# A change to a kernel

A Trainium2 kernel in raw Bass. Each change is traced through the code before it is run; then its result is given, and at the end why.

## The inputs

The reference program's inputs, by name, type and shape:

~~~text
x: float32 [2, 512, 1024]
ctx_4096: float32 [2, 1024, 1024]
L0_attn_attn_qkvw: float32 [1024, 3072]
L0_attn_attn_qkvb: float32 [3072]
L0_attn_attn_ow: float32 [1024, 1024]
L0_attn_attn_ob: float32 [1024]
L0_xattn_x1_scale: float32 [1]
L0_xattn_x1_zp: float32 [1]
L0_xattn_x2_scale: float32 [1]
L0_xattn_x2_zp: float32 [1]
L0_ffn_W_base: float32 [1024, 1024]
L0_ffn_b_base: float32 [1024]
L0_ffn_W_router: float32 [8, 1024]
L0_ffn_A: float32 [8, 16, 1024]
L0_ffn_B: float32 [8, 1024, 16]
~~~

## The kernel

This version passes the check below. Parts that the changes do not touch are left out, as marked.

~~~python
import concourse.bass as bass
from concourse import mybir
from concourse.alu_op_type import AluOpType as ALU
from contextlib import ExitStack
def decoder_layer(nc, xT, x, wqkv, qkvb, ow, ob, ctx_in, scales, wbT, bb, art, bt, out):
    f32, f32r, bf16, u32 = mybir.dt.float32, mybir.dt.float32r, mybir.dt.bfloat16, mybir.dt.uint32
    ACT = mybir.ActivationFunctionType
    AX = mybir.AxisListType.X
    P = 128
    H = x.shape[1]
    TOK = x.shape[0]
    NB = ctx_in.shape[0]
    S = TOK // NB
    KT = H // P
    HD = 32
    HPG = P // HD
    G = H // P
    QT = S // P
    NS = HPG * QT
    UNITS = G * NB
# ... lines 21 to 28 left out
    PACK_HI2, PACK_LO, SHIFT = HD, 2 * HD, 3 * HD
    NT = TOK // P
    PACK_INC = 6 * 16
    FIRST = KT - 1
    es = ExitStack()
    with es:
        KB = 1024
        base = 16512
        def at(name, off, shape, dt):
            return nc.alloc_sbuf_tensor_at(name, shape, dt, offset=base + int(off * KB))
        big_hi = at("big_hi", 0, [P, KT, H], f32r)
        big_lo = at("big_lo", 32, [P, KT, H], f32r)
        big_raw = at("big_raw", 32, [P, KT, H], f32)
# ... lines 42 to 48 left out
        qp = at("qp", 108, [P, 2, HPG, S], f32r)
# ... lines 50 to 60 left out
        m_row = at("m_row", 190.75, [NS, 2, P], f32r)
        bias = at("bias", 191.875, [P, G, 3], f32)
        c_raw = at("c_raw", 192, [P, H], f32)
        ob_sb = at("ob_sb", 200, [P, H], f32)
        c_q = at("c_q", 204, [P, H], bf16)
        m_col = at("m_col", 206, [P, NS], f32)
        sc = at("sc", 206.0625, [P, 12], f32)
        consts = at("consts", 206.125, [P, 4], f32)
        onesb = at("onesb", 206.15625, [P, P], bf16)
        iota = at("iota", 206.40625, [P, NE], f32)
        st = at("st", 206.4375, [P, 2, 2, 6], f32)
        mv = at("mv", 191.78125, [P, 3, 4], f32)
        kcol = at("kcol", 206.5625, [P, 2], f32)
        rt = at("rt", 206.59375, [P, 40], f32)
# ... lines 75 to 88 stand in the diff
        c1_sum = at("c1_sum", 191.75, [P, 2], f32)
        x2T = at("x2T", 64, [P, KT, P], f32)
        x2T_hi = [at(f"x2T_hi{q}", 68 + 4 * q, [P, KT, P], f32r) for q in range(2)]
        x2T_lo = [at(f"x2T_lo{q}", off, [P, KT, P], f32r) for q, off in enumerate((76, 104))]
        art_sb = at("art_sb", 108, [P, KT, ER + NE], f32)
        bt_hi = at("bt_hi", 112.25, [P, H], f32r)
        bt_lo = at("bt_lo", 116.25, [P, H], f32r)
# ... lines 96 to 99 left out
        bt_raw = at("bt_raw", 100, [P, H], f32)
        xb = at("xb", 180, [P, 2, H], f32)
        x2s = at("x2s", 192, [P, 2, H], f32)
        bb_sb = at("bb_sb", 200, [P, H], f32)
        banks = [es.enter_context(nc.psum_tensor(f"bank{i}", [P, 512], f32)) for i in range(8)]
        PROJ0, PROJ1, ST0, CTX = 0, 1, 4, 6
        MAX = (2, 3, 7)
        def rows_bank(s):
# ... lines 108 to 123 stand in the diff
        max_mm rowmax m_mm m_hi_ok m_ok shift_in st_mm exp_ok sum_ok pv_mm r_ok r_mm r_row_ok r_out r_in ctx_ok
        ctx_out const_ok idb_ok ctxq_in ctxq_1 ctxq_2 ctxq_ok c2_out ow_hi ow_lo wb_in const_w
        cs_mm corr_ok sc_ok
        cx_pool cx_hi_ok cx_lo_ok cx_split cx7_hi cx7_lo xr_ok a_half a_mm r1_half r1_ok st1 mv1 ve1 rstd1 nm1 x1_ok qp1 qp2 c1_ok tr_mm c1T_ok
# ... lines 128 to 131 left out
        sem = {n: es.enter_context(nc.semaphore(n)) for n in names}
        big_in = [[es.enter_context(nc.semaphore(f"big_in{b}_{k}")) for k in range(KT)] for b in range(NB)]
        c2_in = [es.enter_context(nc.semaphore(f"c2_in{b}")) for b in range(NB)]
        wv_in = es.enter_context(nc.semaphore("wv_in"))
        by_parity = {n: [es.enter_context(nc.semaphore(f"{n}_{q}")) for q in range(2)]
# ... lines 137 to 152 left out
            return s < UNITS, 1 <= s <= UNITS, s >= 2
        def divides(s):
# ... lines 155 to 160 stand in the diff
        def bank(i, lo=0, hi=512):
            return banks[i][:, lo:hi]
        @block.sync
        def _(sp):
            def load_x(b, k):
                sp.dma_start(big_raw[:, k, b * S:(b + 1) * S], xT[k * P:(k + 1) * P, b * S:(b + 1) * S]).then_inc(big_in[b][k], 16)
            wq_v = wqkv.rearrange("g p a k c -> g p (a k c)")
            for k in range(KT):
                sp.dma_start(w_raw[:, 0:2, k], wqkv[0, :, 0:2, k]).then_inc(big_in[0][k], 16)
# ... lines 170 to 177 left out
            def pack(s, par, j, which):
                rows = slice(j * HD, (j + 1) * HD)
                if which == "q":
                    parts = ((qp, 0, q_hi), (qp, PACK_HI2, q_lo), (qp, PACK_LO, q_hi))
                else:
                    parts = ((kp, 0, k_hi), (kp, PACK_HI2, k_hi), (kp, PACK_LO, k_lo))
                if not isinstance(s, int) or s >= 2:
                    sp.wait_ge(sem["st_mm"], NS * (s - 2) + QT * (j + 1))
                for dst, row, src in parts:
# ... lines 187 to 197 stand in the diff
            def store_recip(u):
                wait_alone(sp, sem["r_row_ok"], u + 1)
                if not isinstance(u, int) or u >= 1:
                    wait_alone(sp, sem["r_in"], 16 * HPG * u)
                sp.dma_start(r_d, r_row[:, :]).then_inc(sem["r_out"], 16)
            def spread_recip(u):
                wait_alone(sp, sem["r_out"], 16 * (u + 1))
                if not isinstance(u, int) or u >= 1:
                    wait_alone(sp, sem["ctx_ok"], u)
                for j in range(HPG):
                    sp.dma_start(r_all[j * HD:(j + 1) * HD, :], r_heads[j:j + 1, :].to_broadcast([HD, S])).then_inc(sem["r_in"], 16)
# ... lines 209 to 213 left out
            def step(s, par, g):
                proj, maxima, finish = stages(s)
# ... lines 216 to 220 left out
                def load_w():
                    if begin:
                        sp.wait_ge(sem["wq_lo"], KT)
                    wait_alone(sp, sem["w_split"], 3 * (g + 1) - 1 + FIRST)
# ... lines 225 to 232 stand in the diff
                    store_recip(s - 2)
                if proj:
                    wait_alone(sp, sem["lo_ok"], 2 * s + 1)
# ... lines 236 to 241 stand in the diff
                    if begin:
# ... lines 243 to 247 left out
                    if 2 not in early:
# ... lines 249 to 254 stand in the diff
                        pack(s, par, 3, "q")
# ... lines 256 to 261 left out
                if isinstance(s, int) and s == 1:
                    sp.dma_start(ob_sb[:, :], ob.rearrange("(a n) -> a n", a=1).to_broadcast([P, H])).then_inc(sem["const_w"], 16)
# ... lines 264 to 267 left out
            with sp.Fori(2, G - 1) as g:
                step(2 * g, 0, g)
# ... lines 270 to 282 stand in the diff
                    sp.wait_ge(sem["r1_ok"], n - 1)
                sp.dma_start(xres[:, q, :], x[n * P:(n + 1) * P, :]).then_inc(by_parity["xr_in"][q], 16)
            def store_x2(n):
                sp.wait_ge(sem["x2_ok"], n + 1)
                sp.dma_start(x2_d[n * P:(n + 1) * P, :], qtmp[:, n % 2, :]).then_inc(by_parity["x2_out"][n % 2], 16)
            def load_x2(n, par):
# ... lines 289 to 291 left out
                if isinstance(n, int):
                    sp.wait_ge(by_parity["x2_out"][par], 16 * (n // 2 + 1))
                sp.dma_start(x2s[:, par, :], x2_d[bass.ds(n * P, P), :]).then_inc(by_parity["x2_in"][par], 16)
# ... lines 295 to 317 stand in the diff
            load_residual(3)
            sp.wait_ge(sem["ctx_out"], 16 * (UNITS - 1))
            load_tile(4)
            sp.wait_ge(sem["a_mm"], 2)
            load_c2(1)
            load_tile(5)
            load_residual(4)
            for k in range(KT):
                sp.dma_start(wb_raw[:, k], wbT[k * P:(k + 1) * P, 0:S]).then_inc(sem["wb_in"], 16)
# ... lines 327 to 335 left out
            load_residual(7)
            store_x2(3)
            sp.wait_ge(sem["xr_ok"], NT)
            sp.dma_start(bb_sb[:, :], bb.rearrange("(a n) -> a n", a=1).to_broadcast([P, H])).then_inc(sem["bt_in"], 16)
            store_x2(4)
            sp.wait_ge(sem["cx_split"], NT // 2)
# ... lines 342 to 349 stand in the diff
            load_x2(3, 1)
# ... lines 351 to 353 left out
            for q in range(2):
                sp.wait_ge(by_parity["x2_out"][q], 16 * NT // 2)
            with sp.Fori(2, NT // 2) as i:
# ... lines 357 to 361 left out
            for half, done in ((1, "o_second"), (0, "o_first")):
                cols = slice(half * 512, (half + 1) * 512)
                sp.wait_ge(sem[done], 1)
                sp.dma_start(out[(NB * S - P):NB * S, cols], r3[:, 1, cols]).then_inc(by_parity["o_out"][1], 16)
            for q in range(2):
                sp.wait_ge(by_parity["o_out"][q], 16 * NT // 2 + 16 * q)
        @block.tensor
        def _(pe):
            def split_mm(dst, lhs, rhs, k, last_k, first=None):
                for n, (a, b) in enumerate(((0, 0), (0, 1), (1, 0))):
# ... lines 372 to 377 stand in the diff
                        pe.wait_ge(sem["cx_lo_ok"], n + 1)
                    else:
                        pe.wait_ge(sem["cx_split"], n + 1 - NT // 2)
                    if n == 1:
                        pe.wait_ge(sem["v_ok"], UNITS)
                    elif n == 2:
                        pe.wait_ge(sem["ctx_ok"], UNITS - 1)
                    elif n == 3:
                        pe.wait_ge(sem["r1_ok"], 1)
                    elif n >= 4:
                        pe.wait_ge(sem["r1_ok"], n - 2 if n == 4 else n - 1)
# ... lines 389 to 395 stand in the diff
                if n == 0:
                    pe.wait_ge(sem["ow_lo"], h * KT + k + 1)
                if k == KT - 1 and n < NT // 2:
                    pe.wait_ge(sem["cx7_lo"], n + 1)
                home = n if n < 2 else 2 + n % 2
                mm = split_mm(bank(out_banks[n][h]), (cx_hi[home][:, k, :], cx_lo[home][:, k, :]),
# ... lines 402 to 404 left out
            def step(s, par, g):
                proj, maxima, finish = stages(s)
# ... lines 407 to 427 left out
                            pe.wait_ge(sem["w_split"], k + 1)
                        elif k == 0:
                            pe.wait_ge(sem["w_split"], FIRST + 2)
                    elif k == 0:
                        pe.wait_ge(sem["w_split"], 3 * g + piece + FIRST)
# ... lines 433 to 447 left out
                def score(n):
# ... lines 449 to 459 stand in the diff
                    if proj:
# ... lines 461 to 463 left out
                    nc.tensor.transpose(banks[rows_bank(s)][0:NS, 0:P], m_col[:, :], ident[:, :]).then_inc(sem["m_mm"], 1)
# ... lines 465 to 471 left out
                def score_t(n):
                    j, t = n // QT, n % QT
                    if n == 0:
                        pe.wait_ge(sem["shift_in"], 32 * (s - 1))
                        if isinstance(s, int) and s == 2:
                            pe.wait_ge(sem["plus_ok"], 1)
                            pe.wait_ge(sem["vT_ok"], 2)
                    if n >= 2:
                        pe.wait_ge(sem["exp_ok"], NS * (s - 2) + n - 1)
                    nc.tensor.matmul(bank(ST0 + n % 2), kp[0:SHIFT + 2, par, j, t * P:(t + 1) * P],
                                     qp[0:SHIFT + 2, par, j, :], start=True, stop=True).then_inc(sem["st_mm"], 1)
                def context():
# ... lines 484 to 490 stand in the diff
                        pe.wait_ge(sem["exp_ok"], NS * (s - 1) - QT + t + 1)
                        for j in range(HPG):
                            mm = nc.tensor.matmul(banks[context_bank(s - 2)][j * HD:(j + 1) * HD, :], v_nat[:, par, t, j * HD:(j + 1) * HD],
# ... lines 494 to 521 stand in the diff
                early = isinstance(s, int) and 1 <= s <= 2
# ... lines 523 to 530 left out
                if first:
                    for k in range(KT):
                        project(k)
                        project(KT + k)
# ... lines 535 to 541 stand in the diff
                    if proj and q % 2 == 0:
                        project(q // 2)
                    if maxima and done < NS and q == score_slot(done, second):
                        score(done)
# ... lines 546 to 553 stand in the diff
                    context()
# ... lines 555 to 694 left out
        def _(act):
# ... lines 696 to 704 left out
            nc.scalar.activation(w_hi[:, 2].rearrange("p k c -> p (k c)"), w_raw[:, 2].rearrange("p k c -> p (k c)"), ACT.Identity).then_inc(sem["wv_hi"], 1)
            def step(s, par, g):
                proj, maxima, finish = stages(s)
                prev = not isinstance(s, int) or s >= 1
                def exp_scores(i):
                    j, t = i // QT, i % QT
                    act.wait_ge(sem["st_mm"], NS * (s - 2) + i + 1)
                    if i == 0 and (not isinstance(s, int) or s >= 3):
                        act.wait_ge(sem["pv_mm"], s - 2)
# ... lines 714 to 725 stand in the diff
                    if isinstance(s, int) and s == 0 and q in (16, 33):
# ... lines 727 to 735 left out
                if proj:
# ... lines 737 to 741 left out
                    nc.scalar.activation(vT[:, :], bank(ST0 if isinstance(s, int) and s <= 1 else PROJ1), ACT.Identity,
                                         bias=bias[:, bass.ds(g, 1), 2:3].rearrange("p a b -> p (a b)")).then_inc(sem["vT_ok"], 1)
# ... lines 744 to 747 left out
            with act.Fori(2, G - 1) as g:
                step(2 * g, 0, g)
                step(2 * g + 1, 1, g)
            step(UNITS - 2, 0, G - 1)
            step(UNITS - 1, 1, G - 1)
            step(UNITS, 0, G)
            step(UNITS + 1, 1, G)
            def split_cx(n):
# ... lines 756 to 768 stand in the diff
                if n == 0:
                    act.wait_ge(sem["ctx_out"], 16 * (UNITS - 1))
# ... lines 771 to 774 left out
                nc.scalar.activation(c1[:, :], quant[:, :], ACT.Identity, bias=consts[:, 3:4], accum_out=c1_sum[:, n % 2:n % 2 + 1]).then_inc(sem["c1_ok"], 1)
# ... lines 776 to 780 left out
            def scale_product(m):
# ... lines 782 to 785 left out
                for h in range(2):
                    last = nc.scalar.activation(qtmp[:, m % 2, h * 512:(h + 1) * 512], bank(product_banks[h]), ACT.Identity,
                                                scale=sc[:, 5:6], bias=kcol[:, 1:2])
                last.then_inc(sem["t_ok"], 1)
            def normalise_x2(m):
                act.wait_ge(sem["nm2"], m + 1)
                nc.scalar.activation(qtmp[:, m % 2, :], x1s[m % 4][:, :], ACT.Identity, scale=mv[:, 1 + m % 2, 2:3], bias=mv[:, 1 + m % 2, 3:4]).then_inc(sem["x2_ok"], 1)
            def round_wb(h, k):
                cols = slice(h * 512, (h + 1) * 512)
                if h == 0:
                    act.wait_ge(sem["wb_in"], 16 * KT)
# ... lines 797 to 803 stand in the diff
                act.wait_ge(sem["xt_mm"], n + 1)
# ... lines 805 to 807 left out
                for h in range(2):
                    mm = nc.scalar.activation(x2T[:, 4 * h:4 * h + 4, :].rearrange("p k c -> p (k c)"), bank(into[h]), ACT.Copy)
                mm.then_inc(sem["xt_ok"], 1)
            def exp_logits(n):
                act.wait_ge(sem["rv3"], n + 1)
                nc.scalar.activation(rt[:, 8:16], rt[:, 0:8], ACT.Exp, bias=rt[:, 16:17]).then_inc(sem["re_ok"], 1)
# ... lines 814 to 887 left out
        def _(pool):
# ... lines 889 to 896 left out
                nc.gpsimd.tensor_tensor(w_lo[:, piece], w_raw[:, piece], w_hi[:, piece].bitcast(f32), ALU.subtract).then_inc(sem["w_split"], 1)
# ... lines 898 to 901 left out
                nc.gpsimd.tensor_tensor(w_lo[:, 1, k], w_raw[:, 1, k], w_hi[:, 1, k].bitcast(f32), ALU.subtract).then_inc(sem["w_split"], 1)
# ... lines 903 to 914 left out
            nc.gpsimd.tensor_tensor(w_lo[:, 2], w_raw[:, 2], w_hi[:, 2].bitcast(f32), ALU.subtract).then_inc(sem["w_split"], 1)
            pool.wait_ge(sem["w_split"], FIRST + 2)
            nc.gpsimd.memset(kp[SHIFT:SHIFT + 2, :, :, :].bitcast(f32), 1.0).then_inc(sem["plus_ok"], 1)
            pool.wait_ge(sem["plus_ok"], 1)
            def step(s, par, g):
                proj, maxima, finish = stages(s)
# ... lines 921 to 924 left out
                if proj:
                    wait_alone(pool, sem["ctxq_in"], 16 * (s + 1))
                    if isinstance(s, int) and s == 0:
                        pool.wait_ge(sem["sc_ok"], 3)
                    nc.gpsimd.tensor_scalar(c_raw[:, :], c_raw[:, :], sc[:, 6:7], sc[:, 3:4], ALU.mult, ALU.add).then_inc(sem["ctxq_1"], 1)
                if split:
                    if not second:
                        split_w(g + 1, 0, 3 * s + 1)
                    split_w(g + 1, 1, 3 * s + 2)
# ... lines 934 to 940 stand in the diff
            def split_tile(n):
                home, q, ks = n if n < 2 else 2 + n % 2, n % 2, slice(0, KT - 1)
                pool.wait_ge(by_parity["a_in"][q], 16 * (n // 2 + 1))
                if n == 0:
                    pool.wait_ge(sem["ctxq_ok"], UNITS)
                elif n == 1:
                    pool.wait_ge(sem["proj_done"], 3 * UNITS)
                elif n == 2:
# ... lines 949 to 957 stand in the diff
            split_tile(0)
            split_tile(1)
# ... lines 960 to 966 stand in the diff
                pool.wait_ge(by_parity["xr_in"][n % 2], 16 * (n // 2 + 1))
                nc.gpsimd.tensor_tensor(xres[:, n % 2, :], xres[:, n % 2, :], ob_sb[:, :], ALU.add).then_inc(sem["xr_ok"], 1)
            def rstd(ve, ok, n, row):
                pool.wait_ge(sem[ve], n)
                nc.gpsimd.tensor_tensor(mv[:, row, 2:3], mv[:, row, 1:2], consts[:, 0:1], ALU.pow).then_inc(sem[ok], 1)
            def add_correction(m):
                pool.wait_ge(sem["corr_ok"], m // (NT // 2) + 1)
                pool.wait_ge(sem["qp1"], m + 1)
                nc.gpsimd.tensor_tensor(x1s[m % 4][:, :], x1s[m % 4][:, :], corr[:, m // (NT // 2), :], ALU.add).then_inc(sem["x1c_ok"], 1)
            def split_wb(h, k):
                cols = slice(h * 512, (h + 1) * 512)
                pool.wait_ge(sem["wb_hi"], h * KT + k + 1)
                raw = big_raw[:, k, cols] if h else wb_raw[:, k, :]
                nc.gpsimd.tensor_tensor(big_lo[:, k, cols], raw, big_hi[:, k, cols].bitcast(f32), ALU.subtract).then_inc(sem["wb_lo_odd"], 1)
            def add_bias(n, par, i):
                pool.wait_ge(by_parity["x2_in"][par], 16 * (i + 1))
                if not isinstance(n, int) or n >= 2:
                    pool.wait_ge(sem["r3_ok"], n - 1)
                elif n == 1:
                    pool.wait_ge(sem["x1c_ok"], NT)
                nc.gpsimd.tensor_tensor(xb[:, par, :], x2s[:, par, :], bb_sb[:, :], ALU.add).then_inc(sem["xb_ok"], 1)
            def rstd1(n):
                rstd("ve1", "rstd1", n + 1, 0)
# ... lines 990 to 997 stand in the diff
            add_correction(0)
            rstd1(2)
# ... lines 1000 to 1002 left out
            rstd1(3)
# ... lines 1004 to 1040 left out
        def _(dve):
# ... lines 1042 to 1062 left out
                nc.vector.tensor_scalar(sc[:, 8:9], sc[:, 3:4], 0.0, QMAX, ALU.max, ALU.min).then_inc(sem["sc_ok"], 1)
                dve.wait_ge(sem["sc_ok"], 1)
                nc.vector.tensor_scalar(sc[:, 7:9], sc[:, 7:9], MAGIC, -MAGIC, ALU.add, ALU.add).then_inc(sem["sc_ok"], 1)
                dve.wait_ge(sem["sc_ok"], 2)
                nc.vector.tensor_tensor(sc[:, 9:10], sc[:, 7:8], sc[:, 1:2], ALU.subtract)
                nc.vector.tensor_tensor(sc[:, 10:11], sc[:, 8:9], sc[:, 3:4], ALU.subtract).then_inc(sem["sc_ok"], 1)
                dve.wait_ge(sem["sc_ok"], 3)
                for n in range(2):
                    last = nc.vector.tensor_scalar(consts[:, 1 + n:2 + n], sc[:, 7 + n:8 + n], MAGIC, None, ALU.add)
                last.then_inc(sem["sc_ok"], 1)
                dve.wait_ge(sem["sc_ok"], 4)
            def divide(u):
                dve.wait_ge(sem["r_in"], 16 * HPG * (u + 1))
                dve.wait_ge(sem["pv_mm"], u + 1)
                if isinstance(u, int) and u >= UNITS - 1:
                    dve.wait_ge(sem["ctx_out"], 16 * (u - 1))
                elif not isinstance(u, int) or u >= 1:
                    dve.wait_ge(sem["ctx_out"], 16 * u)
                nc.vector.tensor_tensor(ctxs[:, :], bank(context_bank(u)), r_all[:, :], ALU.mult).then_inc(sem["ctx_ok"], 1)
            def invert_sums(u, q):
                dve.wait_ge(sem["sum_ok"], NS * (u + 1))
# ... lines 1084 to 1089 left out
                    dve.wait_ge(sem["r_out"], 16 * u)
                nc.vector.tensor_copy(r_row[:, :], banks[CTX][0:NS, P:2 * P]).then_inc(sem["r_row_ok"], 1)
            def step(s, par, g):
                proj, maxima, finish = stages(s)
# ... lines 1094 to 1118 left out
                        dve.wait_ge(sem["pv_mm"], s - 2)
# ... lines 1120 to 1123 left out
                if divides(s):
                    divide(s - 3)
                if finish:
                    invert_sums(s - 2, par)
                for n in range(NS):
                    if maxima:
# ... lines 1130 to 1136 stand in the diff
                        copy_recip(s - 2)
                    if proj and n in (5, 11):
# ... lines 1139 to 1176 left out
            def split_last_group(n):
                home, cols = n if n < 2 else 2 + n % 2, slice(n * P, (n + 1) * P)
                if n == 3:
                    dve.wait_ge(sem["st_mm"], NS * UNITS)
                nc.vector.tensor_copy(cx_hi[home][:, KT - 1, :], ctxs[:, cols]).then_inc(sem["cx7_hi"], 1)
                dve.wait_ge(sem["cx7_hi"], n + 1)
                nc.vector.tensor_tensor(cx_lo[home][:, KT - 1, :], ctxs[:, cols], cx_hi[home][:, KT - 1, :].bitcast(f32), ALU.subtract).then_inc(sem["cx7_lo"], 1)
            invert_sums(UNITS - 1, 1)
            divide(UNITS - 2)
            dve.wait_ge(sem["ctx_ok"], UNITS - 1)
            split_last_group(0)
            copy_recip(UNITS - 1)
            split_last_group(1)
# ... lines 1190 to 1203 stand in the diff
                last.then_inc(sem[a], 1)
                aggregate(row, n, a, b, c)
            def aggregate(row, n, a, b, c):
                wait_alone(dve, sem[a], n)
                nc.vector.bn_aggr(mv[:, row, 0:2], st[:, min(row, 1)].rearrange("p a b -> p (a b)")).then_inc(sem[b], 1)
                dve.wait_ge(sem[b], n)
                nc.vector.tensor_scalar(mv[:, row, 1:2], mv[:, row, 1:2], EPS, None, ALU.add).then_inc(sem[c], 1)
            def minus_mean(row, n, ok, done):
                dve.wait_ge(sem[ok], n)
# ... lines 1213 to 1218 stand in the diff
                    cols = slice(h * 512, (h + 1) * 512)
                    dve.wait_ge(sem["a_mm" if h else "a_half"], n + 1)
                    nc.vector.tensor_tensor(x1s[n % 4][:, cols], bank(out_banks[n][h]), xres[:, n % 2, cols], ALU.add).then_inc(sem["r1_ok" if h else "r1_half"], 1)
                dve.wait_ge(sem["r1_ok"], n + 1)
                dve.wait_ge(sem["r1_half"], n + 1)
                stats(x1s[n % 4], 0, n + 1, "st1", "mv1", "ve1")
            def quantise(n):
                dve.wait_ge(sem["qp1"], n + 1)
                nc.vector.tensor_scalar(quant[:, :], quant[:, :], QMAX, MAGIC, ALU.min, ALU.add).then_inc(sem["qp2"], 1)
            def row_correction(m):
                dve.wait_ge(sem["c1_ok"], m + 1)
                if m >= 1:
                    dve.wait_ge(sem["t_ok"], m)
                nc.vector.tensor_scalar(kcol[:, 0:1], c1_sum[:, m % 2:m % 2 + 1], sc[:, 10:11], sc[:, 11:12], ALU.mult, ALU.add).then_inc(sem["k1"], 1)
                dve.wait_ge(sem["k1"], m + 1)
                nc.vector.tensor_scalar(kcol[:, 1:2], kcol[:, 0:1], sc[:, 5:6], None, ALU.mult).then_inc(sem["kc_ok"], 1)
# ... lines 1235 to 1255 left out
            def route(n):
# ... lines 1257 to 1281 left out
                nc.vector.tensor_tensor(hw[:, :].rearrange("p (e r) -> p e r", r=R), banks[hidden_bank][:, 0:ER].rearrange("p (e r) -> p e r", r=R),
                                        rt[:, 24:32].unsqueeze(2).to_broadcast([P, NE, R]), ALU.mult).then_inc(sem["hw_ok"], 1)
            def split_hw(n):
# ... lines 1285 to 1287 left out
                nc.vector.tensor_copy(hwT_hi[:, :], banks[hw_bank][:, 0:P]).then_inc(sem["hwthi_ok"], 1)
                dve.wait_ge(sem["hwthi_ok"], n + 1)
                nc.vector.tensor_tensor(hwT_lo[:, :], banks[hw_bank][:, 0:P], hwT_hi[:, :].bitcast(f32), ALU.subtract).then_inc(sem["hwtlo_ok"], 1)
            def first_mean(n):
                minus_mean(0, n + 1, "rstd1", "nm1")
            def second_mean(m):
# ... lines 1294 to 1301 stand in the diff
            quantise(1)
            residual_sum(2)
# ... lines 1304 to 1306 left out
            residual_sum(3)
# ... lines 1308 to 1415 left out
def kernel(x, ctx_4096, L0_attn_attn_qkvw, L0_attn_attn_qkvb, L0_attn_attn_ow, L0_attn_attn_ob,
# ... lines 1417 to 1421 left out
    P = 128
    B, S, H = x.shape
    G = H // P
# ... lines 1425 to 1438 left out
    E, R, _ = L0_ffn_A.shape
# ... lines 1440 to 1448 left out
~~~

## The check

Each version is built for the chip and then run in the instruction-level simulator with its race detector on. The run must end, and the outputs must be finite and agree with the reference within bounds. A version can fail by a data race, a semaphore race, a deadlock, NaN or inf, wrong values, a read of memory that it has not written, or a refusal by the build. The simulator fills memory that was never written with NaN and refuses most reads of bytes that still belong to an earlier tile.

## Change 1, to the kernel above

~~~diff
--- before.py
+++ after.py
@@ -75,14 +75,14 @@
         ridx = at("ridx", 206.75, [P, NE], u32)
         c2 = at("c2", 64, [P, NB, KT, H], bf16)
         c1T = at("c1T", 96, [P, 2, KT, P], bf16)
-        cx_raw = at("cx_raw", 100, [P, 2, KT, P], f32)
+        cx_raw = [at(f"cx_raw{q}", off, [P, KT, P], f32) for q, off in enumerate((88, 92, 100, 104))]
         homes = [(192, 196), (80, 84), (108, 112), (116, 120)]
         cx_hi = [at(f"cx_hi{q}", a, [P, KT, P], f32r) for q, (a, _) in enumerate(homes)]
         cx_lo = [at(f"cx_lo{q}", b, [P, KT, P], f32r) for q, (_, b) in enumerate(homes)]
-        quant = at("quant", 124, [P, H], f32)
+        quant = at("quant", 140, [P, H], f32)
         qtmp = at("qtmp", 132, [P, 2, H], f32)
-        xres = at("xres", 140, [P, 2, H], f32)
-        x1s = [at(f"x1s{q}", off, [P, H], f32) for q, off in enumerate((172, 176, 148, 152))]
+        xres = at("xres", 124, [P, 2, H], f32)
+        x1s = [at(f"x1s{q}", off, [P, H], f32) for q, off in enumerate((176, 172, 148, 152))]
         wb_raw = at("wb_raw", 156, [P, KT, H // 2], f32)
         corr = at("corr", 180, [P, NB, H], f32)
         c1 = at("c1", 188, [P, H], bf16)
@@ -108,16 +108,18 @@
             return CTX if isinstance(s, int) and s == UNITS else PROJ0
         def context_bank(u):
             return MAX[1] if isinstance(u, int) and u == UNITS - 2 else CTX
-        out_banks = ((1, 2), (0, 7), (3, 4), (1, 2), (0, 7), (1, 2), (0, 7), (1, 2))
-        sum_banks = ((5, 6), (0, 7))
+        out_banks = ((1, 7), (0, 2), (3, 4), (1, 7), (0, 2), (1, 7), (0, 2), (1, 7))
+        sum_banks = ((5, 6), (0, 2))
         product_banks, c1_bank = (5, 6), 3
-        base_banks, x2_banks, hidden_bank, hw_bank = ((0, 7), (1, 2)), (5, 6), 4, 3
-        first_x2_banks = (0, 7)
+        base_banks, x2_banks, hidden_bank, hw_bank = ((0, 2), (1, 7)), (5, 6), 4, 3
+        first_x2_banks = (0, 2)
         ctx_d = nc.dram_tensor("ctx_scratch", [H, TOK], f32).ap()
         c2_d = nc.dram_tensor("c2_scratch", [NB * KT, P, H], bf16).ap()
         x2_d = nc.dram_tensor("x2_scratch", [TOK, H], f32).ap()
         r_d = nc.dram_tensor("r_scratch", [NS, P], f32).ap()
         r_heads = r_d.rearrange("(j t) q -> j (t q)", t=QT)
+        ow_v = ow.rearrange("(k p) n -> p k n", p=P)
+        wb_v = wbT.rearrange("(k p) n -> p k n", p=P)
         ctx_v = ctx_d.rearrange("(k p) t -> p k t", p=P)
         ctx_tiles = ctx_in.rearrange("b (k p) n -> (b k) p n", p=P)
         names = """x_hi_ok x_lo_ok wq_hi wq_lo bias_in const_in w_in w_hi_ok w_split proj_done hi_ok lo_ok vT_ok vt_mm v_ok
@@ -155,6 +157,12 @@
             return not isinstance(s, int) or s >= 3
         def score_slot(n, second):
             return 6 + (34 * n + 14) // 15 if second else 2 + (38 * n + 14) // 15
+        def transposed_slot(n, third):
+            return 8 + (39 * n + 14) // 15 if third else 2 + 3 * n
+        def raw_home(n):
+            return n if n < 2 else 2 + n % 2
+        def max_bank(s, n):
+            return MAX[1 - n % 2] if isinstance(s, int) and s == UNITS else MAX[n % 3]
         def wait_alone(eng, semaphore, value):
             eng.wait_ge(semaphore, value)
             eng.sem_inc(sem["passed"], 1)
@@ -187,11 +195,18 @@
                     sp.dma_start(dst[row:row + HD, par, j, :].bitcast(f32), src[rows, :].bitcast(f32)).then_inc(packed[j], 16)
             def load_ow(h, projected):
                 sp.wait_ge(sem["proj_done"], projected)
-                for k in range(KT):
-                    sp.dma_start(big_raw[:, k, h * S:(h + 1) * S], ow[k * P:(k + 1) * P, h * S:(h + 1) * S]).then_inc(big_in[h][k], 16)
+                for k in range(0, KT, KT // 2):
+                    sp.dma_start(big_raw[:, k:k + KT // 2, h * S:(h + 1) * S], ow_v[:, k:k + KT // 2, h * S:(h + 1) * S]).then_inc(big_in[h][k], 16)
             def load_c2(b):
                 sp.wait_ge(sem["c2_out"], 16 * KT * (b + 1))
                 sp.dma_start(c2[:, b], c2_d[b * KT:(b + 1) * KT].rearrange("k p n -> p k n")).then_inc(c2_in[b], 16)
+            def load_tile(n):
+                q, ks = n % 2, KT - 1 if n < NT // 2 else KT
+                if 4 <= n < 6:
+                    sp.wait_ge(sem["cx_lo_ok"], n - 1)
+                elif n >= 6:
+                    sp.wait_ge(sem["cx_split"], n - 5)
+                sp.dma_start(cx_raw[raw_home(n)][:, 0:ks], ctx_v[:, 0:ks, n * P:(n + 1) * P]).then_inc(by_parity["a_in"][q], 16)
             def store_context(u, q, gu):
                 wait_alone(sp, sem["ctx_ok"], u + 1)
                 sp.dma_start(ctx_d[bass.ds(gu * P, P), q * S:(q + 1) * S], ctxs[:, :]).then_inc(sem["ctx_out"], 16)
@@ -225,8 +240,6 @@
                     sp.dma_start(w_raw[:].rearrange("p a k c -> p (a k c)"), wq_v[bass.ds(g + 1, 1)].rearrange("a p n -> (a p) n")).then_inc(sem["w_in"], 16)
                 if proj and not begin and par == 0 and (not isinstance(s, int) or s < UNITS - 2):
                     load_w()
-                if isinstance(s, int) and s == UNITS - 1:
-                    load_ow(0, 3 * s)
                 if divides(s) and (not isinstance(s, int) or s < UNITS):
                     store_context(s - 3, 1 - par, g - 2 + par)
                 if finish:
@@ -236,6 +249,11 @@
                     early = range(1 if begin else HPG if isinstance(s, int) and s < 2 else 2)
                     for j in early:
                         pack(s, par, j, "q")
+                if isinstance(s, int) and s == UNITS - 1:
+                    sp.wait_ge(sem["w_split"], 3 * G - 1 + FIRST)
+                    sp.wait_ge(sem["ctx_out"], 16 * (UNITS - 3))
+                    load_tile(0)
+                    load_tile(1)
                 if finish:
                     spread_recip(s - 2)
                 if proj:
@@ -249,6 +267,8 @@
                         pack(s, par, 2, "q")
                 if maxima:
                     store_shift(s, par)
+                if isinstance(s, int) and s >= UNITS - 2:
+                    load_ow(s + 2 - UNITS, 3 * s + 3)
                 if proj:
                     pack(s, par, 2, "k")
                     if 3 not in early:
@@ -270,13 +290,6 @@
                 step(2 * g + 1, 1, g)
             step(UNITS - 2, 0, G - 1)
             step(UNITS - 1, 1, G - 1)
-            def load_tile(n):
-                q, ks = n % 2, KT - 1 if n < NT // 2 else KT
-                if 2 <= n < 6:
-                    sp.wait_ge(sem["cx_lo_ok"], n - 1)
-                elif n >= 6:
-                    sp.wait_ge(sem["cx_split"], n - 5)
-                sp.dma_start(cx_raw[:, q, 0:ks], ctx_v[:, 0:ks, n * P:(n + 1) * P]).then_inc(by_parity["a_in"][q], 16)
             def load_residual(n):
                 q = n % 2
                 if n >= 2:
@@ -295,23 +308,19 @@
             def store(n, par):
                 wait_alone(sp, sem["o_ok"], n + 1)
                 sp.dma_start(out[bass.ds(n * P, P), :], r3[:, par, :]).then_inc(by_parity["o_out"][par], 16)
+            store_context(UNITS - 3, 1, G - 2)
+            store_recip(UNITS - 2)
+            spread_recip(UNITS - 2)
             for j in range(HPG):
                 sp.wait_ge(packed[j], PACK_INC * UNITS)
-            sp.wait_ge(sem["ctx_out"], 16 * (UNITS - 3))
-            load_tile(0)
-            load_tile(1)
-            store_context(UNITS - 3, 1, G - 2)
-            load_ow(1, 3 * UNITS)
-            store_recip(UNITS - 2)
-            spread_recip(UNITS - 2)
-            load_c2(0)
             load_tile(2)
             load_tile(3)
+            load_c2(0)
+            sp.wait_ge(sem["st_mm"], NS * (UNITS - 1))
+            load_residual(0)
             store_shift(UNITS, 0)
             store_recip(UNITS - 1)
             spread_recip(UNITS - 1)
-            sp.wait_ge(sem["pv_mm"], UNITS)
-            load_residual(0)
             load_residual(1)
             store_context(UNITS - 1, 1, G - 1)
             load_residual(2)
@@ -342,8 +351,8 @@
             sp.dma_start(bt_raw[:, :], bt).then_inc(sem["bt_in"], 16)
             sp.wait_ge(sem["a_mm"], NT)
             sp.dma_start(art_sb[:, :, :], art).then_inc(sem["art_in"], 16)
-            for k in range(KT):
-                sp.dma_start(big_raw[:, k, S:2 * S], wbT[k * P:(k + 1) * P, S:2 * S]).then_inc(big_in[1][k], 16)
+            for k in range(0, KT, KT // 2):
+                sp.dma_start(big_raw[:, k:k + KT // 2, S:2 * S], wb_v[:, k:k + KT // 2, S:2 * S]).then_inc(big_in[1][k], 16)
             store_x2(5)
             load_x2(2, 0)
             store_x2(6)
@@ -372,6 +381,7 @@
                     mm = nc.tensor.matmul(dst, lhs[a], rhs[b], start=(k == 0 and n == 0) if first is None else False,
                                           stop=(k == last_k and n == 2))
                 return mm
+            FIRST_HALVES = ((0, 0), (1, 0), (0, 1), (1, 1))
             def out_group(n, h, k):
                 if k == 0 and h == 0:
                     if n < NT // 2:
@@ -389,7 +399,7 @@
                     if n == 6:
                         pe.wait_ge(sem["corr_ok"], NB)
                 if k == 0 and h == 1:
-                    if n < 2:
+                    if n == 1:
                         pe.wait_ge(sem["sum_ok"], NS * UNITS)
                     elif n == 2:
                         pe.wait_ge(sem["exp_ok"], NS * UNITS)
@@ -449,11 +459,13 @@
                     j, t = n // QT, n % QT
                     if t == 0:
                         pe.wait_ge(packed[j], PACK_INC * s)
-                    if n >= 3:
+                    if n >= 2 and isinstance(s, int) and s == UNITS:
+                        pe.wait_ge(sem["sum_ok"], NS * (s - 1) + n - 1)
+                    elif n >= 3:
                         pe.wait_ge(sem["sum_ok"], NS * (s - 1) + n - 2)
                     elif n == 0 and (not isinstance(s, int) or s >= 2):
                         pe.wait_ge(sem["sum_ok"], NS * (s - 1))
-                    nc.tensor.matmul(bank(MAX[n % 3]), qp[0:SHIFT, 1 - par, j, t * P:(t + 1) * P],
+                    nc.tensor.matmul(bank(max_bank(s, n)), qp[0:SHIFT, 1 - par, j, t * P:(t + 1) * P],
                                      kp[0:SHIFT, 1 - par, j, :], start=True, stop=True).then_inc(sem["max_mm"], 1)
                 def maxima_to_rows():
                     pe.wait_ge(sem["rowmax"], NS * s)
@@ -484,7 +496,7 @@
                     pe.wait_ge(sem["v_ok"], s - 1)
                     pe.wait_ge(sem["r_row_ok"], s - 1)
                     if isinstance(s, int) and s == UNITS:
-                        pe.wait_ge(sem["sum_ok"], NS * (s - 1) + NS - 2)
+                        pe.wait_ge(sem["sum_ok"], NS * s - 1)
                     elif proj and divides(s):
                         pe.wait_ge(sem["ctx_ok"], s - 2)
                     for t in range(QT):
@@ -494,28 +506,27 @@
                                                   probs[:, j, t, :], start=(t == 0), stop=(t == QT - 1), skip_group_check=True)
                     mm.then_inc(sem["pv_mm"], 1)
                 def scores_and_first_tiles():
-                    groups = [(n, 0, k) for n in range(2) for k in range(KT - 1)]
+                    groups = [(n, h, k) for n, h in FIRST_HALVES[0:3] for k in range(KT - 1)]
                     done = 0
                     for n in range(NS):
                         score(n)
                         if n == 2:
                             recip_to_rows()
                         score_t(n)
-                        until = 0 if n < 6 else 2 * (n - 5) if n < 9 else n - 1 if n < NS - 1 else len(groups)
-                        while done < until:
+                        while NS * done < len(groups) * (n + 1):
                             out_group(*groups[done])
                             done += 1
                     maxima_to_rows()
                     context()
                 def last_scores_and_first_tiles():
-                    groups = [(n, 1, k) for n in range(2) for k in range(KT - 1)] + [(n, h, KT - 1) for n in range(2) for h in range(2)]
+                    groups = [FIRST_HALVES[3] + (k,) for k in range(KT - 1)] + [(n, h, KT - 1) for n in range(2) for h in range(2)]
                     for done in range(2):
                         out_group(*groups[done])
                     recip_to_rows()
                     done = 2
                     for n in range(NS):
                         score_t(n)
-                        while done < min(n + 3, len(groups)):
+                        while NS * done < len(groups) * (n + 2) and done < len(groups):
                             out_group(*groups[done])
                             done += 1
                     context()
@@ -535,7 +546,7 @@
                     for k in range(KT):
                         project(2 * KT + k)
                     return
-                done = 0
+                done, turned, third = 0, 0, isinstance(s, int) and s == 2
                 for q in range(3 * NS):
                     if early and q == KT:
                         transpose_v()
@@ -546,8 +557,9 @@
                         done += 1
                     if maxima and q == 3 * NS - 3:
                         maxima_to_rows()
-                    if finish and q % 3 == 2:
-                        score_t(q // 3)
+                    if finish and turned < NS and q == transposed_slot(turned, third):
+                        score_t(turned)
+                        turned += 1
                     if finish and q == 6:
                         recip_to_rows()
                 if finish:
@@ -714,12 +726,13 @@
                     nc.scalar.activation(probs[:, j, t, :], bank(ST0 + i % 2), ACT.Exp).then_inc(sem["exp_ok"], 1)
                 def exp_sum(n):
                     act.wait_ge(sem["rowmax"], NS * (s - 1) + n + 1)
-                    nc.scalar.activation(bank(MAX[n % 3]), bank(MAX[n % 3]), ACT.Exp, bias=m_col[:, n:n + 1],
+                    nc.scalar.activation(bank(max_bank(s, n)), bank(max_bank(s, n)), ACT.Exp, bias=m_col[:, n:n + 1],
                                          accum_out=l_col[:, 1 - par, n:n + 1]).then_inc(sem["sum_ok"], 1)
-                done = 0
+                done, turned, third = 0, 0, isinstance(s, int) and s == 2
                 for q in range(3, 3 * NS + 3):
-                    if finish and q % 3 == 0:
-                        exp_scores(q // 3 - 1)
+                    if finish and turned < NS and q == transposed_slot(turned, third) + 1:
+                        exp_scores(turned)
+                        turned += 1
                     if maxima and done < NS and q == (score_slot(done, isinstance(s, int) and s == 1) + 3 if proj else 3 * done + 3):
                         exp_sum(done)
                         done += 1
@@ -756,13 +769,15 @@
                 q = n % 2
                 act.wait_ge(by_parity["a_in"][q], 16 * (n // 2 + 1))
                 act.wait_ge(sem["a_mm"], n - 1)
-                nc.scalar.activation(cx_hi[2 + q][:].rearrange("p k c -> p (k c)"), cx_raw[:, q].rearrange("p k c -> p (k c)"), ACT.Identity).then_inc(sem["cx_hi_ok"], 1)
+                nc.scalar.activation(cx_hi[2 + q][:].rearrange("p k c -> p (k c)"), cx_raw[raw_home(n)][:].rearrange("p k c -> p (k c)"), ACT.Identity).then_inc(sem["cx_hi_ok"], 1)
             def normalise_x1(n):
                 act.wait_ge(sem["nm1"], n + 1)
                 nc.scalar.activation(x1s[n % 4][:, :], x1s[n % 4][:, :], ACT.Identity, scale=mv[:, 0, 2:3], bias=mv[:, 0, 3:4]).then_inc(sem["x1_ok"], 1)
                 act.wait_ge(sem["x1_ok"], n + 1)
                 if n >= 1:
                     act.wait_ge(sem["c1_ok"], n)
+                else:
+                    act.wait_ge(sem["pv_mm"], UNITS)
                 nc.scalar.activation(quant[:, :], x1s[n % 4][:, :], ACT.Relu, scale=sc[:, 4:5], bias=sc[:, 1:2]).then_inc(sem["qp1"], 1)
             def centre_c1(n):
                 act.wait_ge(sem["qp2"], n + 1)
@@ -797,7 +812,7 @@
                     act.wait_ge(sem["a_half"], NT)
                     raw = wb_raw[:, k, :]
                 else:
-                    act.wait_ge(big_in[1][k], 48)
+                    act.wait_ge(big_in[1][k // 4 * 4], 48)
                     raw = big_raw[:, k, cols]
                 nc.scalar.activation(big_hi[:, k, cols], raw, ACT.Identity).then_inc(sem["wb_hi"], 1)
             def copy_x2T(n, into=x2_banks):
@@ -934,7 +949,7 @@
                     split_w(g + 1, 2, 3 * s + 3)
             def split_ow(h, k):
                 cols = slice(h * S, (h + 1) * S)
-                pool.wait_ge(big_in[h][k], 48 - 16 * h)
+                pool.wait_ge(big_in[h][k // 4 * 4], 48 - 16 * h)
                 nc.gpsimd.tensor_scalar(big_hi[:, k, cols], big_raw[:, k, cols], 1.0, 0.0, ALU.mult, ALU.add).then_inc(sem["ow_hi"], 1)
                 pool.wait_ge(sem["ow_hi"], h * KT + k + 1)
                 nc.gpsimd.tensor_tensor(big_lo[:, k, cols], big_raw[:, k, cols], big_hi[:, k, cols].bitcast(f32), ALU.subtract).then_inc(sem["ow_lo"], 1)
@@ -949,9 +964,9 @@
                     pool.wait_ge(sem["pv_mm"], UNITS - 1)
                 else:
                     pool.wait_ge(sem["st_mm"], NS * UNITS)
-                nc.gpsimd.tensor_scalar(cx_hi[home][:, ks], cx_raw[:, q, ks], 1.0, 0.0, ALU.mult, ALU.add).then_inc(sem["cx_pool"], 1)
+                nc.gpsimd.tensor_scalar(cx_hi[home][:, ks], cx_raw[raw_home(n)][:, ks], 1.0, 0.0, ALU.mult, ALU.add).then_inc(sem["cx_pool"], 1)
                 pool.wait_ge(sem["cx_pool"], n + 1)
-                nc.gpsimd.tensor_tensor(cx_lo[home][:, ks], cx_raw[:, q, ks], cx_hi[home][:, ks].bitcast(f32), ALU.subtract).then_inc(sem["cx_lo_ok"], 1)
+                nc.gpsimd.tensor_tensor(cx_lo[home][:, ks], cx_raw[raw_home(n)][:, ks], cx_hi[home][:, ks].bitcast(f32), ALU.subtract).then_inc(sem["cx_lo_ok"], 1)
             steps_of(pool, step)
             for k in range(KT):
                 split_ow(0, k)
@@ -960,7 +975,6 @@
             for k in range(KT):
                 split_ow(1, k)
             split_tile(2)
-            split_tile(3)
             def residual(n):
                 if n == 0:
                     pool.wait_ge(sem["const_w"], 16)
@@ -990,8 +1004,9 @@
             def rstd2(m):
                 rstd("ve2", "rstd2", m + 1, 1 + m % 2)
             residual(0)
+            rstd1(0)
+            split_tile(3)
             residual(1)
-            rstd1(0)
             residual(2)
             rstd1(1)
             residual(3)
@@ -1130,7 +1145,7 @@
                         dve.wait_ge(sem["max_mm"], NS * (s - 1) + n + 1)
                         if n == 0 and (not isinstance(s, int) or s >= 2):
                             dve.wait_ge(sem["m_mm"], s - 1)
-                        nc.vector.reduce_max(m_col[:, n:n + 1], bank(MAX[n % 3]), AX, negate=True).then_inc(sem["rowmax"], 1)
+                        nc.vector.reduce_max(m_col[:, n:n + 1], bank(max_bank(s, n)), AX, negate=True).then_inc(sem["rowmax"], 1)
                     if early and n == 2:
                         copy_v()
                     if finish and n == 2:
@@ -1190,14 +1205,10 @@
             split_last_group(2)
             nc.vector.tensor_scalar(sc[:, 11:12], sc[:, 9:10], sc[:, 10:11], float(H), ALU.mult, ALU.mult).then_inc(sem["sc_ok"], 1)
             nc.vector.tensor_scalar(consts[:, 3:4], consts[:, 1:2], -1.0, None, ALU.mult).then_inc(sem["sc_ok"], 1)
-            split_last_group(3)
-            dve.wait_ge(sem["cx7_lo"], NT // 2)
-            divide(UNITS - 1)
-            dve.wait_ge(sem["sc_ok"], 6)
             def split_cx(n):
                 q = n % 2
                 dve.wait_ge(sem["cx_hi_ok"], n + 1 - NT // 2)
-                nc.vector.tensor_tensor(cx_lo[2 + q][:, :], cx_raw[:, q], cx_hi[2 + q][:, :].bitcast(f32), ALU.subtract).then_inc(sem["cx_split"], 1)
+                nc.vector.tensor_tensor(cx_lo[2 + q][:, :], cx_raw[2 + q][:, :], cx_hi[2 + q][:, :].bitcast(f32), ALU.subtract).then_inc(sem["cx_split"], 1)
             def stats(r, row, n, a, b, c):
                 for h in range(2):
                     last = nc.vector.bn_stats(st[:, min(row, 1), h, :], r[:, h * 512:(h + 1) * 512])
@@ -1213,6 +1224,8 @@
                 nc.vector.tensor_scalar(mv[:, row, 3:4], mv[:, row, 0:1], mv[:, row, 2:3], -1.0, ALU.mult, ALU.mult).then_inc(sem[done], 1)
             def residual_sum(n):
                 dve.wait_ge(sem["xr_ok"], n + 1)
+                if n == 0:
+                    dve.wait_ge(sem["r_out"], 16 * UNITS)
                 if n >= 4:
                     dve.wait_ge(sem["x2_ok"], n - 3)
                 for h in range(2):
@@ -1294,8 +1307,11 @@
                 minus_mean(1 + m % 2, m + 1, "rstd2", "nm2")
             residual_sum(0)
             first_mean(0)
+            split_last_group(3)
+            dve.wait_ge(sem["cx7_lo"], NT // 2)
+            divide(UNITS - 1)
+            residual_sum(1)
             quantise(0)
-            residual_sum(1)
             first_mean(1)
             row_correction(0)
             column_correction(0)
~~~

### Trace

**Step 1. Hunks.**
- Buffers: `cx_raw` becomes four 4 KiB homes at 88, 92, 100, 104. `quant` 124→140, `xres` 140→124, `x1s[0]`/`x1s[1]` swap 172/176.
- Banks: 7 and 2 swap in `out_banks`, `sum_banks`, `base_banks`, `first_x2_banks`. `ow_v`, `wb_v` views are added.
- `transposed_slot`, `raw_home`, `max_bank` are new.
- SP: `load_ow` uses two DMAs per half and moves into steps 14 and 15. `load_tile` moves up; its wait now covers `4 <= n < 6`, not `2 <= n < 6`. Tiles 0, 1 load in step 15, tiles 2, 3 after `spread_recip(UNITS - 2)`. `load_residual(0)` moves up. The upper `wb` load is batched.
- PE: `FIRST_HALVES` order, `sum_ok` waits, out-groups spread over the scores, transposed scores by slot.
- ACT: matching slots, a `pv_mm` wait before the first `quant`.
- Pool: `big_in[h][k // 4 * 4]`, `split_tile(3)` after `rstd1(0)`.
- DVE: `max_bank`, last split and divide moved behind `residual_sum(0)`, `sc_ok` 6 wait removed, `r_out` wait added.

**Step 2. Sizes.** S=512, TOK=1024, NB=2, KT=8, QT=4, NS=16, UNITS=16, NT=8. Each raw tile is 8·128·4 = 4 KiB. `c2` spans 64–96, so raw homes 0 and 1 (88–96) lie in `c2[:, 1]`. Is batch 1 of `c2` loaded over them? `load_c2(1)` follows `sp.wait_ge(sem["a_mm"], 2)`, and tiles 0 and 1 were split before their products. Ordered.

**Step 3. What held 88–96 before?** The declarations at lines 42–48 are left out. The added wait is `w_split >= 3*8-1+7 = 30`, the form `load_w` uses before overwriting `w_raw`. It fits that buffer; the unseen offset is not guessed.

**Step 4. Are tile 0/1 contents in DRAM?** Step 15 issues `store_context(12)`, then waits `ctx_out >= 16*13`. Units 0..12 include group 6, batch 0 (unit 12). Tiles below 4 read only groups 0..6 of batch 0. Nothing later is in flight on `ctx_out`, so the full count proves all thirteen stores.

**Step 5. `load_ow`.** Step 14 waits `proj_done >= 45`: batch 0's last projection is unit 14. Step 15 waits 48 for batch 1. `big_in[0][0]` and `[0][4]` reach 48, `big_in[1][0]` and `[1][4]` reach 32 after `ow` and 48 after `wb`. Pool and ACT wait on those totals. Does the wait block SP into a cycle? `store_shift` comes before it, and the shift depends on maxima near slot 45; the last projection is slot 46. Nothing shown needs a later SP DMA for it.

**Step 6. Slots.** `transposed_slot(15, True)` = 8+599//15 = 47, inside 48 trips; ACT's matching trip 48 is below 51. For other steps 2+3n gives 2, 23 (n=7), 47, the old slots.

**Step 7. Banks in step 16.** `max_bank` alternates 3 (even) and 2 (odd). Score n≥2 waits `sum_ok >= 240+n-1`, so score n-2 is finished. Context unit 14 uses bank 3 and waits 255, covering n=14. Tile 0's second half takes bank 7, last used in step 15, and score 0 waits 240. Tile 1's second half takes bank 2 after `sum_ok` 256. No collision.

**Step 8. `a_in`.** Tiles 0 and 2 share `a_in[0]`; tiles 1 and 3 share `a_in[1]`. Pool does `pool.wait_ge(by_parity["a_in"][q], 16 * (n // 2 + 1))`: 16 for tiles 0 and 1, 32 for 2 and 3. Formerly tile 2 waited `cx_lo_ok >= 1` and tile 3 `cx_lo_ok >= 2`, so Pool had passed the first wait. Those waits are gone. Does another edge replace them?

**Step 9. Tile 2.** SP first does `store_recip(14)`, waiting `r_row_ok >= 15`. That needs PE's `recip_to_rows()` in step 16, at n==2. `groups` has 21 entries. At n=0, `NS * done < 21` admits two; at n=1, `< 42` admits a third. All three are tile 0, half 0, and the first waits `cx_lo_ok >= 1`. Thus Pool finished tile 0 before the reciprocal transpose, and tile 2's increments come after Pool's wait for 16. This one is ordered, indirectly.

**Step 10. Tile 3.** The same chain must show `split_tile(1)` past its wait. Tile 1's first entry is index 7, admitted when 112 < 21(n+1), n=5. `recip_to_rows()` is at n=2, earlier. The other SP waits before `load_tile(3)` include:
- `store_context(13)` and `spread_recip(14)`: `ctx_ok >= 14`, from DVE `divide(13)`, which waits `r_in`, `pv_mm`, `ctx_out`;
- `r_out >= 16*15`: SP's own DMA;
- `packed[j] >= 96*16`: SP's own DMAs, apart from step 0's first keys for j = 0 and 1, which ACT packs.

None comes from Pool after `split_tile(1)`'s wait. The `st_mm >= 240` wait stands after `load_tile(3)`. `load_tile(3)` has no wait of its own.

**Step 11. Does SP's queue order the two?** The Trainium skill's page "DMA: Bandwidth & Descriptors" says completion is not FIFO per issuing engine, and that two DMAs in flight sharing one semaphore can fill an earlier count with the later one's increments. Pool's wait for 16 on `a_in[1]` can be met by a mixture of tile 1 and tile 3 increments. Tile 3 writes 104–108, a different home, so the writes do not overlap; the shared counter is the fault. If the wait passed early, Pool would read unfinished bytes at 92–96.

**Step 12. Remaining moves.** `xres` at 124 is loaded after `st_mm >= 240`; unit 15 uses parity 1, though `kp`'s offset is left out. `quant` at 140 waits `pv_mm >= 16`. `x1s[0]` waits `r_out >= 256`. The removed `sc_ok` 6 wait: later DVE waits such as `r1_ok >= 1` follow completion of later DVE instructions, and ACT's `centre_c1` waits `qp2`, incremented after them.

**Step 13. Cycles at the tail.** `residual_sum(0)` needs tile 0's last piece, from `split_last_group(0)`, issued earlier. `rstd1(0)` before `split_tile(3)` needs tiles 0 and 1 and `r_out >= 256`, but not tile 3's split. `divide(15)` needs `pv_mm` 16, after tiles 0 and 1 only. No cycle appears.

**Step 14. Weighing.** Tiles 0 and 2 close through the reciprocal chain; tiles 1 and 3 do not, on any printed line. The forecast is a semaphore race on `a_in[1]`, met around `load_tile(3)`. A stale read is its possible consequence and ranks behind it. The main doubt is whether the detector counts two DMAs of one queue as ordered.

Verdict before the run: it fails with a semaphore race (chance of passing: 22 in 100).

### Result

The version failed with a data race.

~~~text
RaceCondition: Single-core race (core 0)
WRITE(mv_82) without proper synchronization with prior op READ(mv_82) which is Activation instruction #553, but this WRITE is only synchronized with Activation instructions through #552.
Prior Instruction I-4429 : ACT Activation wait:S[nm1]>=1 out=[dt.float32@x1s0_103_set:[[1024, 128], [1, 1024]]] in=[dt.float32@x1s0_103_set:[[1024, 128], [1, 1024]], dt.float32@mv_82_set+3:[[12, 128], [1, 1]], dt.float32@mv_82_set+2:[[12, 128], [1, 1]], 0] func=ActivationFunctionType.Identity  update:S[x1_ok]++1
Current Instruction I-4961 :  PL TensorTensor wait:S[ve1]>=2 out=[dt.float32@mv_82_set+2:[[12, 128], [1, 1]]] in=[dt.float32@mv_82_set+1:[[12, 128], [1, 1]], dt.float32@consts_78_set:[[4, 128], [1, 1]]] op=AluOpType.pow  update:S[rstd1]++1
~~~

## Trying a fix

The WRITE is Pool's `ALU.pow` in `rstd1(1)`, into `mv[:, 0, 2:3]` after `ve1` >= 2. The prior READ is `normalise_x1(0)` on ACT, instruction #553, which takes that cell as its scale and raises `x1_ok`; the write is ordered only through #552. Formerly DVE ran `quantise(0)`, with its wait for `qp1` >= 1, before `residual_sum(1)`. ACT raises `qp1` after waiting for `x1_ok` >= 1, so the second `ve1` implied the read was over. The change puts `residual_sum(1)` before `quantise(0)`, so `ve1` reaches 2 without it. While every tile uses `mv` row 0, a repair has to order each `rstd1(n)` after the previous row's read. Waiting for `x1_ok` in `rstd1` keeps the new DVE order, which moving `quantise(0)` back would undo. `first_mean(1)` still follows `quantise(0)`, and the printed `residual_sum(2)` follows `quantise(1)`.

~~~diff
--- before.py
+++ after.py
@@ -1001,4 +1001,6 @@
                 nc.gpsimd.tensor_tensor(xb[:, par, :], x2s[:, par, :], bb_sb[:, :], ALU.add).then_inc(sem["xb_ok"], 1)
             def rstd1(n):
+                if n >= 1:
+                    pool.wait_ge(sem["x1_ok"], n)
                 rstd("ve1", "rstd1", n + 1, 0)
             def rstd2(m):
~~~

Pool now writes row n's `rstd` only after `x1_ok` >= n, raised by the activation that read row n - 1. No cycle is added: that activation needs `nm1` >= n, hence only `rstd1` >= n. The next `x1_ok` increment needs the `rstd1` increment behind this wait, so it cannot race with it. The order of `a_in[1]` in steps 8 to 11 is untouched; it or a later lost order may still be reported, which is the main risk. Chance of passing: 77 in 100.

The patched version passed the check.

The run confirms that no reported fault lay behind the first; the patched version was not run on a chip. The wait cures the fault and keeps the new DVE order. "hence only `rstd1` >= n" is too narrow: for n = 2, `x1_ok` >= 2 also stands behind ACT's `pv_mm` wait. For n = 2 the wait adds nothing, since `quantise(1)` precedes `residual_sum(2)`.

## Why change 1 failed

The deciding rule comes from the code and the message: a reused cell needs a chain from each reader of its old value on another engine to its next writer. Before the change, a wait inside a DVE call about `quant` supplied that chain for `mv` row 0.

A chip is exposed too: the Trainium skill's architecture page calls unsynchronised access by independent engines a real hazard. A late ACT would scale tile 0 by tile 1's factor; whether timing ever permits that was not run.

The trace in hindsight. No step visited the swap of `quantise(0)` and `residual_sum(1)`. Step 1 records only that the split and divide moved behind `residual_sum(0)`. Step 13 then examines the tail for cycles, never for reuse of `mv` row 0, as if the place of `quantise` carried no protection. The printed code showed the reuse: `stats(x1s[n % 4], 0, ...)` and `rstd("ve1", "rstd1", n + 1, 0)` take one row for every tile.

Steps 8 to 11 forecast a race on `a_in[1]`. The patched version leaves those lines as they were, and its check reported nothing, so as a forecast of the checker's verdict that was wrong. Step 14's claim that no printed line closes tiles 1 and 3 was wrong too. Step 10 set aside `r_out >= 16*15` and the `packed[j]` waits as SP's own DMAs. By the DMA page each engine's increment lands only after every earlier write of that engine, and a DMA of 16 or 32 rows runs on all 16 engines. The store behind `r_out` and the last packs are issued after tile 1's load, so their full counts, waited for before `load_tile(3)`, put tile 3's increments after tile 1's. That chain is reasoned from the page and was not run on a chip.

To carry over. When calls on one engine swap places, list the waits inside each call and check which reused cells, here a statistics row written by Pool and read by ACT, relied on those waits before their next write.
